# A change to a kernel

A Trainium2 kernel in raw Bass. Each change is traced through the code before it is run; then its result is given, and at the end why.

## The inputs

The reference program's inputs, by name, type and shape:

~~~text
x: float32 [64, 64, 128]
ctx_1024: float32 [64, 64, 128]
L0_xattn_Wq: float32 [128, 1024]
L0_xattn_Wk: float32 [128, 1024]
L0_xattn_Wv: float32 [128, 1024]
L0_xattn_Wo: float32 [1024, 128]
L0_ffn_scale: float32 [128]
L0_ffn_centroids: float32 [8, 128]
L0_ffn_up_w: float32 [8, 128, 512]
L0_ffn_down_w: float32 [8, 256, 128]
~~~

## The kernel

This version passes the check below. Parts that the changes do not touch are left out, as marked.

~~~python
from contextlib import ExitStack
import concourse.bass as bass
from concourse import mybir
F32 = mybir.dt.float32
F32R = mybir.dt.float32r
BF16 = mybir.dt.bfloat16
U32 = mybir.dt.uint32
I32 = mybir.dt.int32
ALU = mybir.AluOpType
ACT = mybir.ActivationFunctionType
AX_X = mybir.AxisListType.X
P = 128
D = 128
SEQ = 64
TOKENS = 4096
HEADS = 16
HD = 64
TILES = TOKENS // P
TPG = 4
GROUPS = TILES // TPG
GT = TPG * P
HALF = HEADS // 2 * SEQ
BLK = 32
NBLK = HEADS * SEQ // BLK
# ... lines 25 to 27 left out
EXPERTS = 8
HID = 256
ROW = 2 * D + 4
ID_AT = 2 * D
REGION = TOKENS + P
# ... lines 33 to 39 stand in the diff
    ctx_v = ctx.rearrange("(g t p) d -> g p t d", t=TPG, p=P)
    ctxt_v = ctx_t.rearrange("d (g n) -> g d n", g=GROUPS)
    table = nc.dram_tensor("sorted_rows", (EXPERTS * REGION + FT * P, ROW), F32)
    with ExitStack() as es:
        def sb(name, shape, dt=F32):
            return es.enter_context(nc.sbuf_tensor(name, shape, dt))
        def sem(name):
# ... lines 47 to 55 stand in the diff
        m_sb = sb("m_sb", [P, HEADS, D])
        upw = sb("upw", [P, EXPERTS * 2 * HID])
        downw = sb("downw", [P, EXPERTS * 2 * D])
        scale_b = sb("scale_b", [P, D])
        centT = sb("centT", [P, EXPERTS])
# ... lines 61 to 67 left out
        blk_r = sb("blk_r", [P, P], F32R)
# ... lines 69 to 76 left out
        ctxN = sb("ctxN", [P, 2, TPG, D])
# ... lines 78 to 84 left out
        gq = sb("gq", [P, 2, HEADS, GT])
        turned = sb("turned", [P, 2 * HALF])
        turned_p = sb("turned_p", [P, 2 * HALF])
# ... lines 88 to 91 left out
        max_rows = sb("max_rows", [P, 2, 2 * HALF], BF16)
        probs = sb("probs", [P, 2, 2 * HALF])
# ... lines 94 to 98 left out
        inv_rows = sb("inv_rows", [P, 2, 2 * HALF], F32R)
        ut = sb("ut", [P, 2, HEADS, P])
        weights = ut[:].rearrange("p a (b h) d -> p (a b) h d", b=2)
# ... lines 102 to 122 left out
        place = sb("place", [P, TPG, EXPERTS])
# ... lines 124 to 145 left out
        room = gq[:, 0].rearrange("p h n -> p (h n)")
# ... lines 147 to 161 left out
        xres_in = sem("xres_in")
        ctxT_in = sem("ctxT_in")
        ctxN_in = sem("ctxN_in")
# ... lines 165 to 180 left out
        xT_hi_out = sem("xT_hi_out")
        xT_lo_out = sem("xT_lo_out")
        g_ready = sem("g_ready")
        g_out = sem("g_out")
# ... lines 185 to 188 left out
        exp_done = sem("exp_done")
        inv_found = sem("inv_found")
        inv_spread = sem("inv_spread")
        inv_ready = sem("inv_ready")
        probs_ready = sem("probs_ready")
        u_ready = sem("u_ready")
        u_out = sem("u_out")
        y_ready = sem("y_ready")
        x2_done = sem("x2_done")
        xl_done = sem("xl_done")
        base_done = sem("base_done")
# ... lines 200 to 203 left out
        dots_taken = sem("dots_taken")
        onehot_done = sem("onehot_done")
        ranks_ready = sem("ranks_ready")
        ranks_taken = sem("ranks_taken")
# ... lines 208 to 218 left out
        act_done = sem("act_done")
        actT_ready = sem("actT_ready")
        actT_out = sem("actT_out")
        down_ready = sem("down_ready")
        fout_done = sem("fout_done")
# ... lines 224 to 230 stand in the diff
                    group(1 + k + 2 * i, (1 + k) % 2, True, True)
            group(GROUPS - 1, (GROUPS - 1) % 2, True, False)
        def ffn_pairs(eng, pair):
            for k in range(0, FB, 2):
                pair(k, k, 0, k)
            with eng.Fori(1, FT // FB) as i:
# ... lines 237 to 242 left out
        class Chain:
            def __init__(self, eng, sem):
                self.eng, self.sem, self.base, self.n = eng, sem, 0, 0
            def mark(self, ins):
                ins.then_inc(self.sem, 1)
                self.n += 1
            def wait(self):
                self.eng.wait_ge(self.sem, self.base + self.n)
            def then(self, ins):
                self.mark(ins)
                self.wait()
# ... lines 254 to 261 left out
        def _(sp):
# ... lines 263 to 268 left out
            sp.dma_start(ctxN[:, 0], ctx_v[0]).then_inc(ctxN_in, 16)
            sp.dma_start(xres[:, 0], x_v[0]).then_inc(xres_in, 16)
            sp.dma_start(scale_b[:], scale.to_broadcast([P, D])).then_inc(small_in, 16)
# ... lines 272 to 276 left out
            def group(g, par, has_prev, has_next):
                if not has_next:
# ... lines 279 to 282 left out
                if has_prev:
                    sp.wait_ge(x2_done, TPG * g)
                sp.dma_start(ctxT[:, 1 - par, :], ctxt_v[g + 1]).then_inc(ctxT_in, 16)
                sp.wait_ge(ctxN_in, 16 * (g + 1))
                sp.dma_start(ctxN[:, 1 - par], ctx_v[g + 1]).then_inc(ctxN_in, 16)
                sp.wait_ge(xres_in, 16 * (g + 1))
                sp.dma_start(xres[:, 1 - par], x_v[g + 1]).then_inc(xres_in, 16)
            groups(sp, group)
            sp.wait_ge(tiles_found, 1)
            sp.wait_ge(padded, 16 * EXPERTS)
            sp.wait_ge(scattered, 16 * (TILES + 1))
# ... lines 294 to 302 left out
        def _(pool):
# ... lines 304 to 311 left out
            seq.wait()
            seq.mark(nc.gpsimd.affine_select(out=ident[:], in_=ident[:], compare_op=ALU.not_equal, fill=1.0,
                                             base=0, pattern=[[-1, P]], channel_multiplier=1))
            for q in range(P // BLK):
                seq.then(nc.gpsimd.affine_select(out=id32f[:], in_=id32f[:], compare_op=ALU.not_equal, fill=1.0,
                                                 base=-BLK * q, pattern=[[-1, BLK]], channel_multiplier=1))
            for q in range(P // SEQ):
                seq.then(nc.gpsimd.memset(blk_f[q * SEQ:(q + 1) * SEQ, q * SEQ:(q + 1) * SEQ], 1.0))
            seq.mark(nc.gpsimd.iota(expert_m8[:], pattern=[[1, EXPERTS]], base=-EXPERTS, channel_multiplier=0,
                                    allow_small_or_imprecise_dtypes=True))
            seq.mark(nc.gpsimd.iota(region_of[:], pattern=[[REGION, EXPERTS]], base=0, channel_multiplier=0,
                                    allow_small_or_imprecise_dtypes=True))
            seq.mark(nc.gpsimd.iota(token_f[:], pattern=[[P, TPG]], base=0, channel_multiplier=1,
                                    allow_small_or_imprecise_dtypes=True))
            seq.mark(nc.gpsimd.iota(part_f[:], pattern=[[0, 1]], base=0, channel_multiplier=1,
                                    allow_small_or_imprecise_dtypes=True))
            seq.mark(nc.gpsimd.iota(tile_no[:], pattern=[[1, FT]], base=0, channel_multiplier=0,
                                    allow_small_or_imprecise_dtypes=True))
            seq.mark(nc.gpsimd.iota(pad_row[:, ID_AT:ID_AT + 1].bitcast(I32), pattern=[[0, 1]], base=NO_TOKEN,
                                    channel_multiplier=0))
            seq.mark(nc.gpsimd.memset(upto[:], 1.0))
            seq.mark(nc.gpsimd.memset(before_b[:], 1.0))
            seq.wait()
            seq.mark(nc.gpsimd.affine_select(out=upto[:], in_=upto[:], compare_op=ALU.is_ge, fill=0.0, base=0,
                                             pattern=[[1, EXPERTS], [-1, EXPERTS]], channel_multiplier=0))
            seq.mark(nc.gpsimd.affine_select(out=before_b[:], in_=before_b[:], compare_op=ALU.is_gt, fill=0.0,
                                             base=0, pattern=[[1, P]], channel_multiplier=-1))
            seq.wait()
            nc.gpsimd.memset(power[:], -0.5).then_inc(consts_made, 1)
            nc.gpsimd.memset(seen[:], 0.0).then_inc(consts_made, 1)
            pool.dma_start(table[EXPERTS * REGION:, :].rearrange("(t p) r -> p t r", p=P),
                           pad_row[:].unsqueeze(1).to_broadcast([P, FT, ROW])).then_inc(scattered, 16)
# ... lines 344 to 353 left out
            def spread_max(s, par):
                pool.wait_ge(max_found, 3 * (s + 1))
                if not (isinstance(s, int) and s < 2):
                    pool.wait_ge(shifted, s - 1)
                nc.gpsimd.tensor_tensor(
                    max_rows[:, par].rearrange("p (b j) -> p b j", j=BLK),
                    neg_max[:, par].unsqueeze(2).to_broadcast([P, NBLK, BLK]),
                    id32b[:].unsqueeze(1).to_broadcast([P, NBLK, BLK]), ALU.mult).then_inc(max_spread, 1)
# ... lines 362 to 368 stand in the diff
                    id32f[:].unsqueeze(1).to_broadcast([P, NBLK, BLK]), ALU.mult).then_inc(inv_spread, 1)
            def residual(g, par):
                pool.wait_ge(xl_done, TPG * (g + 1))
                nc.gpsimd.tensor_tensor(rows[:, par, :, D:2 * D], x2[:], xl[:], ALU.add).then_inc(base_done, 1)
                nc.gpsimd.tensor_copy(rows[:, par, :, ID_AT:ID_AT + 1].bitcast(U32),
                                      token_f[:].unsqueeze(2)).then_inc(base_done, 1)
                pool.wait_ge(base_done, 3 * g + 2)
                settle_p(0)
                nc.gpsimd.tensor_scalar(token_f[:], token_f[:], float(GT), None, ALU.add).then_inc(base_done, 1)
            def scatter(g, par):
                pool.wait_ge(place_done, g + 1)
                pool.wait_ge(xn_done, TPG * (g + 1))
                pool.wait_ge(base_done, 3 * (g + 1))
# ... lines 382 to 385 left out
                        in_=rows[:, par, t, :], in_offset=None).then_inc(scattered, 16)
            def group(g, par, has_prev, has_next):
                for t in range(TPG):
                    s = TPG * g + t
                    if t == 0 and has_next:
# ... lines 391 to 399 stand in the diff
                        scatter(g - 1, 1 - par)
            root_x(0)
            groups(pool, group)
            spread_inv(TILES - 1, 1)
            last = GROUPS - 1
# ... lines 405 to 427 left out
        def _(pe):
            mm = nc.tensor.matmul
            pe.wait_ge(weights_in, 64)
            for n, (left, right) in enumerate(((wqT, wkT), (wvT, wo_sb))):
                for q in range(HEADS // 4):
                    for h in (4 * q, 4 * q + 2, 4 * q + 1, 4 * q + 3):
                        r = HD * (h % 2)
                        b = banks[4 * n + 2 * (q % 2) + h % 2]
# ... lines 436 to 438 left out
                        last = mm(b[:, at:at + D], left[r:r + HD, h // 2, :], right[r:r + HD, h // 2, :],
# ... lines 440 to 444 left out
            mm(MISC[:, 0:EXPERTS], ones_f[:], cent_sq[:], start=True, stop=True).then_inc(norm_ready, 1)
            def turn_x(g):
                pe.wait_ge(ln1_done, TPG * (g + 1))
                for t in range(TPG):
                    last = nc.tensor.transpose(MISC[:, t * P:(t + 1) * P], xln[:, t, :], ident[:])
# ... lines 450 to 456 stand in the diff
                    for b in range(2):
                        last = mm(S_BANK[t % 2][half][b * SEQ:(b + 1) * SEQ, :],
                                  ctxT[:, par, t * P + b * SEQ:t * P + (b + 1) * SEQ],
                                  gq[:, par, 8 * half:8 * half + 8, t * P + b * SEQ:t * P + (b + 1) * SEQ],
                                  start=True, stop=True, skip_group_check=True)
                last.then_inc(scores_ready, 1)
            def shift(s, b):
                pe.wait_ge(max_spread, s + 1)
                for half in range(2):
# ... lines 466 to 492 stand in the diff
                    last = nc.tensor.transpose(MISC[:, t * P:(t + 1) * P], rows[:, par, t, 0:D], ident[:])
                last.then_inc(xnT_ready, 1)
            def dots(g):
                pe.wait_ge(xnT_out, g + 1)
                for t in range(TPG):
                    last = mm(MISC[:, t * EXPERTS:(t + 1) * EXPERTS], xnT[:, t * P:(t + 1) * P], centT[:],
                              start=True, stop=True)
                last.then_inc(dots_ready, 1)
            def ranks(g):
                pe.wait_ge(onehot_done, g + 1)
                n = TPG * EXPERTS
                mm(MISC[:, 0:n], before_b[:], onehot[:].rearrange("p t e -> p (t e)"), start=True, stop=False)
                mm(MISC[:, 0:n], ones_b[:], earlier[:].rearrange("p t e -> p (t e)"),
                   start=False, stop=True).then_inc(ranks_ready, 1)
            pe.wait_ge(norm_taken, 1)
            turn_x(0)
            pe.wait_ge(a_split, HEADS // 2)
# ... lines 510 to 598 stand in the diff
            pe.wait_ge(dots_taken, last + 1)
            ranks(last)
            pe.wait_ge(ranks_taken, last + 1)
            mm(MISC[:, 0:EXPERTS], ones_b[:], seen[:], start=True, stop=True).then_inc(counts_ready, 1)
            pe.wait_ge(tiles_found, 1)
            pe.wait_ge(ffn_in, 32)
            def pair(j, k, turn, static):
# ... lines 606 to 612 left out
                for n in range(2):
                    mm(UP_BANK[n][:, :], fxT[:, n * P:(n + 1) * P], upw[:, bass.ds(e[n] * (2 * HID), 2 * HID)],
# ... lines 615 to 621 left out
                for n in range(2):
# ... lines 623 to 625 left out
                    for c in range(2):
                        last = mm(DOWN_BANK[n][:, 0:D], actT[:, n, c * P:(c + 1) * P],
# ... lines 628 to 631 left out
        def _(sc):
            copy = nc.scalar.copy
            for n in range(2):
                for q in range(HEADS // 4):
                    sc.wait_ge(fold_ready, 4 * n + q + 1)
                    for r in range(2):
                        b = banks[4 * n + 2 * (q % 2) + r]
                        src = b[:, 0:2 * D].rearrange("p (k d) -> p k d", k=2)
                        if n == 0:
                            copy(a_hi[:, 4 * q + r:4 * q + r + 3:2, :], src).then_inc(a_split, 1)
                        else:
                            copy(m_sb[:, 4 * q + r:4 * q + r + 3:2, :], src).then_inc(m_copied, 1)
            def turned_x(g):
                sc.wait_ge(xT_ready, g + 1)
# ... lines 646 to 667 stand in the diff
            turned_x(0)
            for h in range(HEADS):
                queries_out(0, h, 0)
# ... lines 671 to 693 stand in the diff
                copy(fxT[:], TURN_BANK[:, 0:2 * P]).then_inc(fxT_out, 1)
                for n in range(2):
                    sc.wait_ge(up_ready, j + n + 1)
                    nc.scalar.activation(gate[:, n, :], UP_BANK[n][:, HID:2 * HID], ACT.Silu).then_inc(gated, 1)
                for n in range(2):
                    sc.wait_ge(actT_ready, j + n + 1)
                    copy(actT[:, n, :], ACT_BANK[n][:, 0:HID]).then_inc(actT_out, 1)
            ffn_pairs(sc, pair)
        @block.vector
        def _(dve):
# ... lines 704 to 708 left out
            seq.mark(v.tensor_copy(id32b[:], id32f[:]))
            seq.mark(v.tensor_copy(blk_b[:], blk_f[:]))
            seq.mark(v.tensor_copy(blk_r[:], blk_f[:]))
            seq.mark(v.tensor_copy(ones_b[:], ones_f[:]))
            seq.wait()
# ... lines 714 to 716 left out
            def statistics(src, stats, mv):
                for t in range(TPG):
                    seq.mark(v.bn_stats(stats[:, t, :], src[:, t, :]))
                seq.wait()
                settle_v()
                for t in range(TPG):
                    seq.mark(v.bn_aggr(mv[:, t, :], stats[:, t, :]))
                seq.wait()
# ... lines 725 to 728 left out
            def norm_x(g):
                dve.wait_ge(rstd1_done, g + 1)
                if not (isinstance(g, int) and g == 0):
# ... lines 732 to 735 left out
            def split_x(g):
                dve.wait_ge(xT_hi_out, g + 1)
                v.tensor_tensor(xT_lo[:], MISC[:], xT_hi[:].bitcast(F32), ALU.subtract).then_inc(xT_lo_out, 1)
            def across_halves(dst, src):
                for q in range(P // BLK):
                    seq.mark(v.tensor_copy(dst[q * BLK:(q + 1) * BLK, :], src[(q ^ 1) * BLK:((q ^ 1) + 1) * BLK, :]))
                seq.wait()
            def maxima(s, b):
                dve.wait_ge(scores_ready, s + 1)
                for half in range(2):
                    seq.mark(v.transpose(turned[:, half * HALF:(half + 1) * HALF], S_BANK[b][half][:]))
                seq.wait()
                seq.then(v.tensor_reduce(key_max[:], turned[:].rearrange("p (b k) -> p b k", k=BLK), AX_X, ALU.max))
                across_halves(key_max2, key_max)
                seq.then(v.tensor_tensor(top[:], key_max[:], key_max2[:], ALU.max))
                if not (isinstance(s, int) and s < 2):
                    dve.wait_ge(max_spread, s - 1)
                v.tensor_scalar(neg_max[:, b], top[:], -1.0, None, ALU.mult).then_inc(max_found, 1)
                dve.wait_ge(max_found, 3 * s + 1)
                for q in (1, 3):
                    r = slice(q * BLK, (q + 1) * BLK)
# ... lines 757 to 764 stand in the diff
                if not (isinstance(s, int) and s < 2):
                    dve.wait_ge(inv_spread, s - 1)
                seq.then(v.reciprocal(inv[:, b], total[:]))
                seq.then(v.tensor_copy(inv_hi[:], inv[:, b]))
                for q in (1, 3):
                    r = slice(q * BLK, (q + 1) * BLK)
# ... lines 771 to 787 stand in the diff
                statistics(x2, stats2, mv2)
                var = mv2[:, :, 1]
                seq.then(v.tensor_scalar(spread2[:, 0, :], var, LN_EPS, None, ALU.add))
                seq.then(v.reciprocal(var_inv[:], spread2[:, 0, :]))
                seq.then(v.tensor_tensor(var_inv[:], var, var_inv[:], ALU.mult))
                v.tensor_scalar(spread2[:, 1, :], var_inv[:], RMS_EPS, None, ALU.add).then_inc(spread2_done, 1)
            def norm_x2(g, par):
# ... lines 795 to 802 left out
                                           in1=scale_b[:], op0=ALU.mult, op1=ALU.mult).then_inc(xn_done, 1)
                dve.wait_ge(xn_done, TPG * (g + 1))
                for t in range(TPG):
                    seq.mark(v.tensor_tensor_reduce(square[:, t, :], rows[:, par, t, 0:D], rows[:, par, t, 0:D], 1.0, 0.0,
                                                    ALU.mult, ALU.add, norm2[:, t:t + 1]))
# ... lines 808 to 820 stand in the diff
                                         ALU.is_le))
                seq.then(v.tensor_tensor(cand[:], cand[:], experts(expert_m8[:]), ALU.mult))
                seq.then(v.tensor_reduce(chosen[:], cand[:], AX_X, ALU.min))
                seq.then(v.tensor_tensor(onehot[:], experts(expert_m8[:]),
                                         chosen[:].unsqueeze(2).to_broadcast([P, TPG, EXPERTS]), ALU.is_equal))
                seq.then(v.tensor_copy(earlier[:, 0, :], seen[:]))
                for t in range(1, TPG):
                    seq.then(v.tensor_tensor(earlier[:, t, :], earlier[:, t - 1, :], onehot[:, t - 1, :], ALU.add))
                v.tensor_tensor(seen[:], earlier[:, TPG - 1, :], onehot[:, TPG - 1, :],
                                ALU.add).then_inc(onehot_done, 1)
            def places(g, par):
                dve.wait_ge(ranks_ready, g + 1)
                v.tensor_tensor(place[:], MISC[:, 0:TPG * EXPERTS].rearrange("p (t e) -> p t e", e=EXPERTS),
                                region_of[:].unsqueeze(1).to_broadcast([P, TPG, EXPERTS]),
                                ALU.add).then_inc(ranks_taken, 1)
                dve.wait_ge(ranks_taken, g + 1)
                seq.then(v.tensor_tensor(place[:], place[:], onehot[:], ALU.mult))
                seq.then(v.tensor_reduce(place_f[:], place[:], AX_X, ALU.add))
                v.tensor_copy(place_u[:, par, :], place_f[:]).then_inc(place_done, 1)
            for q in range(HEADS // 4):
                dve.wait_ge(a_split, 2 * q + 2)
                for r in range(2):
                    b = banks[2 * (q % 2) + r]
                    v.tensor_tensor(a_lo[:, 4 * q + r:4 * q + r + 3:2, :],
                                    b[:, 0:2 * D].rearrange("p (k d) -> p k d", k=2),
                                    a_hi[:, 4 * q + r:4 * q + r + 3:2, :].bitcast(F32),
                                    ALU.subtract).then_inc(a_rest, 1)
            measure_x(0)
            norm_x(0)
# ... lines 850 to 884 stand in the diff
            with dve.Fori(0, LOOPS) as i:
                seq.loop(i, DVE_PER_TURN)
                for k in range(2):
                    group(1 + k + 2 * i, (1 + k) % 2, True, True)
# ... lines 889 to 902 stand in the diff
            seq.then(v.tensor_copy(count[:], MISC[:, 0:EXPERTS]))
            seq.mark(v.tensor_tensor(pad_at[:], count[:], region_of[:], ALU.add))
            seq.then(v.tensor_scalar(count_i[:], count[:], float(P - 1), None, ALU.add))
            seq.mark(v.tensor_scalar(count_i[:], count_i[:], P.bit_length() - 1, None, ALU.logical_shift_right))
            seq.wait()
            v.tensor_scalar(pad_u[:], pad_at[:], part_f[:, 0:1], None, ALU.add).then_inc(pads_found, 1)
            seq.then(v.tensor_copy(ntile[:], count_i[:]))
            seq.then(v.tensor_tensor(upto[:], upto[:], ntile[:].unsqueeze(1).to_broadcast([P, EXPERTS, EXPERTS]),
                                     ALU.mult))
            seq.then(v.tensor_reduce(cumul[:], upto[:], AX_X, ALU.add))
            seq.then(v.tensor_tensor(done[:], tile_no[:].unsqueeze(2).to_broadcast([P, FT, EXPERTS]),
                                     cumul[:].unsqueeze(1).to_broadcast([P, FT, EXPERTS]), ALU.is_ge))
            seq.mark(v.tensor_reduce(tile_e[:], done[:], AX_X, ALU.add))
            seq.then(v.tensor_tensor(done_n[:], done[:], ntile[:].unsqueeze(1).to_broadcast([P, FT, EXPERTS]),
                                     ALU.mult))
            seq.then(v.tensor_reduce(tile_b[:], done_n[:], AX_X, ALU.add))
            seq.then(v.tensor_tensor(tile_b[:], tile_no[:], tile_b[:], ALU.subtract))
            seq.mark(v.tensor_scalar(tile_r[:], tile_e[:], float(REGION), None, ALU.mult))
            seq.then(v.tensor_scalar(tile_e[:], tile_e[:], float(EXPERTS - 1), None, ALU.min))
            seq.then(v.scalar_tensor_tensor(out=tile_r[:], in0=tile_b[:], scalar=float(P), in1=tile_r[:],
                                            op0=ALU.mult, op1=ALU.add))
            seq.mark(v.tensor_copy(t_expert[:], tile_e[:]))
            seq.then(v.tensor_copy(t_row[:], tile_r[:]))
            v.memset(spare_v[:], 0.0).then_inc(tiles_found, 1)
            def pair(j, k, turn, static):
                for n in range(2):
                    dve.wait_ge(gated, j + n + 1)
                    v.tensor_tensor(act[:, n, :], gate[:, n, :], UP_BANK[n][:, 0:HID], ALU.mult).then_inc(act_done, 1)
                for n in range(2):
                    dve.wait_ge(down_ready, j + n + 1)
# ... lines 933 to 939 stand in the diff
    from concourse import bacc
    from concourse.bass_utils import run_bass_kernel_spmd
    def lay(a):
        return np.ascontiguousarray(a)
# ... lines 944 to 963 left out
    return r.results[0]["out"].reshape(TOKENS // SEQ, SEQ, D)
~~~

## The check

Each version is built for the chip and then run in the instruction-level simulator with its race detector on. The run must end, and the outputs must be finite and agree with the reference within bounds. A version can fail by a data race, a semaphore race, a deadlock, NaN or inf, wrong values, a read of memory that it has not written, or a refusal by the build. The simulator fills memory that was never written with NaN and refuses most reads of bytes that still belong to an earlier tile.

## Change 1, to the kernel above

~~~diff
--- before.py
+++ after.py
@@ -33,7 +33,8 @@
 NO_TOKEN = 1 << 20
 FT = 40
 FB = 8
-HEADS_AT = {0: ([], []), 1: ([0, 1, 2], [3, 4, 5]), 2: ([6, 7, 8], [9, 10, 11]), 3: ([12], [13, 14, 15])}
+HEADS_AT = [[[], [], [], []], [[0], [1, 2], [3, 4], [5]], [[6], [7, 8], [9], [10]], [[11], [12, 13], [14], [15]]]
+MISC_HEADS = (1, 3, 5, 6, 8, 10, 11, 13, 15)
 LOOPS = (GROUPS - 2) // 2
 def xattn_ffn(nc, x, ctx, ctx_t, wq_t, wk_t, wv_t, wo, scale, cent_t, up_w, down_w, out):
     x_v = x.rearrange("(g t p) d -> g p t d", t=TPG, p=P)
@@ -47,9 +48,8 @@
             return es.enter_context(nc.semaphore(name))
         banks = [es.enter_context(nc.psum_tensor(f"bank{i}", [P, 512], F32)) for i in range(8)]
         S_BANK = [banks[0:2], banks[2:4]]
-        G_BANK = banks[4:6]
         Y_BANK, MISC = banks[4], banks[5]
-        U_BANK = banks[6:8]
+        U_BANK, R_BANK = banks[6], banks[7]
         TURN_BANK, UP_BANK, ACT_BANK, DOWN_BANK = banks[0], banks[2:4], banks[4:6], banks[6:8]
         a_hi = sb("a_hi", [P, HEADS, D], F32R)
         a_lo = sb("a_lo", [P, HEADS, D], F32R)
@@ -224,7 +224,9 @@
         settled = sem("settled")
         stored = [sem(f"out{k}_stored") for k in range(FB)]
         block = es.enter_context(nc.Block())
-        def groups(eng, group, per_group=None):
+        def g_bank(h):
+            return MISC if h in MISC_HEADS else Y_BANK
+        def groups(eng, group):
             group(0, 0, False, True)
             with eng.Fori(0, LOOPS) as i:
                 for k in range(2):
@@ -362,7 +364,7 @@
             def spread_inv(s, par):
                 pool.wait_ge(inv_found, 2 * (s + 1))
                 if not (isinstance(s, int) and s < 2):
-                    pool.wait_ge(inv_ready, s - 1)
+                    pool.wait_ge(inv_ready, 2 * (s - 1))
                 nc.gpsimd.tensor_tensor(
                     inv_rows[:, par].rearrange("p (b j) -> p b j", j=BLK),
                     inv[:, par].unsqueeze(2).to_broadcast([P, NBLK, BLK]),
@@ -391,9 +393,9 @@
                         root_x(g + 1)
                     if t == 2 and has_prev:
                         root_x2(g - 1)
-                    spread_max(s, t % 2)
                     if t >= 1 or has_prev:
                         spread_inv(s - 1, (t + 1) % 2)
+                    spread_max(s, t % 2)
                     if t == 2 and has_prev:
                         residual(g - 1, 1 - par)
                     if t == 3 and has_prev:
@@ -450,7 +452,7 @@
                 last.then_inc(xT_ready, 1)
             def queries(g, h, par):
                 for n, (a, b) in enumerate(((a_hi, xT_hi), (a_lo, xT_hi), (a_hi, xT_lo))):
-                    last = mm(G_BANK[h % 2][:, :], a[:, h, :], b[:], start=(n == 0), stop=(n == 2))
+                    last = mm(g_bank(h)[:, :], a[:, h, :], b[:], start=(n == 0), stop=(n == 2))
                 last.then_inc(g_ready, 1)
             def scores(s, t, par):
                 for half in range(2):
@@ -466,27 +468,28 @@
                     last = mm(S_BANK[b][half][:, :], blk_b[:], max_rows[:, b, half * HALF:(half + 1) * HALF],
                               start=False, stop=True, skip_group_check=True)
                 last.then_inc(shifted, 1)
-            def spread(s, b):
-                pe.wait_ge(inv_spread, s + 1)
-                for half in range(2):
-                    last = mm(S_BANK[b][half][:, :], blk_r[:], inv_rows[:, b, half * HALF:(half + 1) * HALF],
-                              start=True, stop=True)
-                last.then_inc(inv_ready, 1)
-            def values(s, t, par, b2):
-                pe.wait_ge(probs_ready, 2 * (s + 1))
-                for b in range(2):
-                    for half in range(2):
-                        n = 2 * b + half
-                        if not (isinstance(s, int) and s == 0 and n < 2):
-                            pe.wait_ge(u_out, 4 * s + n - 1)
-                        mm(U_BANK[half][:, :], ctxN[b * SEQ:(b + 1) * SEQ, par, t, :],
-                           probs[b * SEQ:(b + 1) * SEQ, b2, half * HALF:(half + 1) * HALF],
-                           start=True, stop=True).then_inc(u_ready, 1)
-            def project(s, b2):
-                pe.wait_ge(u_out, 4 * (s + 1))
-                for h in range(HEADS):
+            def spread(s, b, half):
+                if half == 0:
+                    pe.wait_ge(inv_spread, s + 1)
+                else:
+                    pe.wait_ge(probs_ready, 2 * s + 1)
+                mm(R_BANK[:, :], blk_r[:], inv_rows[:, b, half * HALF:(half + 1) * HALF],
+                   start=True, stop=True).then_inc(inv_ready, 1)
+            def values(s, t, par, b2, n):
+                half, b = n // 2, n % 2
+                if b == 0:
+                    pe.wait_ge(probs_ready, 2 * s + half + 1)
+                if n:
+                    pe.wait_ge(u_out, 4 * s + n)
+                mm(U_BANK[:, :], ctxN[b * SEQ:(b + 1) * SEQ, par, t, :],
+                   probs[b * SEQ:(b + 1) * SEQ, b2, half * HALF:(half + 1) * HALF],
+                   start=True, stop=True).then_inc(u_ready, 1)
+            def project(s, b2, half):
+                pe.wait_ge(u_out, 4 * s + 2 * (half + 1))
+                for h in range(HEADS // 2 * half, HEADS // 2 * (half + 1)):
                     last = mm(Y_BANK[:, 0:D], ut[:, b2, h, :], m_sb[:, h, :], start=(h == 0), stop=(h == HEADS - 1))
-                last.then_inc(y_ready, 1)
+                if half:
+                    last.then_inc(y_ready, 1)
             def turn_normed(g, par):
                 pe.wait_ge(xn_done, TPG * (g + 1))
                 for t in range(TPG):
@@ -510,89 +513,95 @@
             pe.wait_ge(xT_hi_out, 1)
             pe.wait_ge(xT_lo_out, 1)
             for h in range(HEADS):
-                if h >= 2:
-                    pe.wait_ge(g_out, h - 1)
+                before = [k for k in range(h) if g_bank(k) is g_bank(h)]
+                if before:
+                    pe.wait_ge(g_out, before[-1] + 1)
                 queries(0, h, 0)
             pe.wait_ge(ctxT_in, 16)
             pe.wait_ge(ctxN_in, 16)
+            def heads_at(g, par, has_prev, t, place):
+                for h in HEADS_AT[t][place]:
+                    bank = g_bank(h)
+                    if t == 1 and h == 0:
+                        pe.wait_ge(xT_hi_out, g + 2)
+                        pe.wait_ge(xT_lo_out, g + 2)
+                    before = [k for k in range(h) if g_bank(k) is bank]
+                    if bank is Y_BANK and not any(k in sum(HEADS_AT[t], []) for k in before):
+                        if t == 3 or has_prev:
+                            pe.wait_ge(x2_done, TPG * g + t - 2)
+                    if t == 3 and bank is MISC and h == HEADS_AT[t][0][0] and has_prev:
+                        pe.wait_ge(dots_taken, g)
+                    elif before:
+                        pe.wait_ge(g_out, HEADS * (g + 1) + before[-1] + 1)
+                    queries(g + 1, h, 1 - par)
+            def last_in(bank, t):
+                return max(h for h in sum(HEADS_AT[t], []) if g_bank(h) is bank)
             def group(g, par, has_prev, has_next):
                 for t in range(TPG):
                     s = TPG * g + t
-                    before, after = HEADS_AT[t] if has_next else ([], [])
-                    if t == 3 and has_prev:
-                        dots(g - 1)
                     if t == 0:
                         pe.wait_ge(g_out, HEADS * (g + 1))
                         pe.wait_ge(ctxT_in, 16 * (g + 1))
+                    if t == 3 and has_prev:
+                        dots(g - 1)
                     if t >= 2 or has_prev:
-                        pe.wait_ge(probs_ready, 2 * (s - 1))
+                        pe.wait_ge(exp_done, 2 * (s - 1))
                     scores(s, t, par)
+                    tv, pv = (t - 2, par) if t >= 2 else (t + 2, 1 - par)
+                    if t >= 2 or has_prev:
+                        spread(s - 2, t % 2, 0)
+                    if has_next:
+                        heads_at(g, par, has_prev, t, 0)
                     if t >= 1 or has_prev:
                         shift(s - 1, (t + 1) % 2)
-                    if t == 1 and has_next:
-                        pe.wait_ge(xT_hi_out, g + 2)
-                        pe.wait_ge(xT_lo_out, g + 2)
-                    for h in before:
-                        heads_out(g, t, h, before, has_prev)
-                        queries(g + 1, h, 1 - par)
-                    if t == 2 and not has_prev:
-                        pe.wait_ge(ctxN_in, 16)
+                    if t >= 2 or has_prev:
+                        spread(s - 2, t % 2, 1)
+                        if t == 2:
+                            pe.wait_ge(ctxN_in, 16 * (g + 1))
+                        values(s - 2, tv, pv, t % 2, 0)
+                    if has_next:
+                        heads_at(g, par, has_prev, t, 1)
+                    if t >= 2 or has_prev:
+                        values(s - 2, tv, pv, t % 2, 1)
+                    if has_next:
+                        heads_at(g, par, has_prev, t, 2)
+                    if t >= 2 or has_prev:
+                        values(s - 2, tv, pv, t % 2, 2)
+                        if has_next and HEADS_AT[t][0]:
+                            pe.wait_ge(g_out, HEADS * (g + 1) + last_in(Y_BANK, t) + 1)
+                        elif not (isinstance(g, int) and s <= 2):
+                            pe.wait_ge(x2_done, s - 2)
+                        project(s - 2, t % 2, 0)
+                        values(s - 2, tv, pv, t % 2, 3)
+                    if has_next:
+                        heads_at(g, par, has_prev, t, 3)
+                    if t == 0 and has_next:
+                        turn_x(g + 1)
+                    if t >= 2 or has_prev:
+                        project(s - 2, t % 2, 1)
                     if t == 2 and has_prev:
-                        pe.wait_ge(ctxN_in, 16 * (g + 1))
-                    if t >= 2:
-                        values(s - 2, t - 2, par, t % 2)
-                    elif has_prev:
-                        values(s - 2, t + 2, 1 - par, t % 2)
-                    for h in after:
-                        heads_out(g, t, h, before, has_prev)
-                        queries(g + 1, h, 1 - par)
-                    if t >= 1 or has_prev:
-                        spread(s - 1, (t + 1) % 2)
+                        if has_next:
+                            pe.wait_ge(g_out, HEADS * (g + 1) + last_in(MISC, t) + 1)
+                        turn_normed(g - 1, 1 - par)
                     if t == 3 and has_prev:
                         if has_next:
-                            pe.wait_ge(g_out, HEADS * (g + 2))
+                            pe.wait_ge(g_out, HEADS * (g + 1) + last_in(MISC, t) + 1)
                         else:
                             pe.wait_ge(dots_taken, g)
                         ranks(g - 1)
-                    if t >= 2 or has_prev:
-                        if before:
-                            pe.wait_ge(g_out, HEADS * (g + 1) + max(h for h in before + after if h % 2 == 0) + 1)
-                        if not (isinstance(g, int) and s <= 2):
-                            pe.wait_ge(x2_done, s - 2)
-                        project(s - 2, t % 2)
-                    if t == 0 and has_next:
-                        if has_prev:
-                            pe.wait_ge(g_out, HEADS * (g + 1))
-                        turn_x(g + 1)
-                    if t == 2 and has_prev:
-                        if has_next:
-                            pe.wait_ge(g_out, HEADS * (g + 1) + 12)
-                        else:
-                            pe.wait_ge(ranks_taken, g - 1)
-                        turn_normed(g - 1, 1 - par)
-            def heads_out(g, t, h, before, has_prev):
-                first = h in HEADS_AT[t][0][:2] if h % 2 == 0 else h == min(k for k in sum(HEADS_AT[t], []) if k % 2)
-                if not first:
-                    pe.wait_ge(g_out, HEADS * (g + 1) + h - 1)
-                elif h % 2 == 0:
-                    if t == 3 or has_prev:
-                        pe.wait_ge(x2_done, TPG * g + t - 2)
-                    pe.wait_ge(g_out, HEADS * (g + 1) + h - 1)
-                elif t == 2:
-                    pe.wait_ge(g_out, HEADS * (g + 1) + h - 1)
-                elif t == 3 and has_prev:
-                    pe.wait_ge(dots_taken, g)
             groups(pe, group)
-            s = TILES
             last = GROUPS - 1
-            shift(s - 1, 1)
-            values(s - 2, 2, last % 2, 0)
-            spread(s - 1, 1)
-            pe.wait_ge(x2_done, s - 2)
-            project(s - 2, 0)
-            values(s - 1, 3, last % 2, 1)
-            pe.wait_ge(x2_done, s - 1)
-            project(s - 1, 1)
+            for s in (TILES, TILES + 1):
+                spread(s - 2, s % 2, 0)
+                if s == TILES:
+                    shift(s - 1, 1)
+                spread(s - 2, s % 2, 1)
+                for n in range(3):
+                    values(s - 2, TPG + s - 2 - TILES, last % 2, s % 2, n)
+                pe.wait_ge(x2_done, s - 2)
+                project(s - 2, s % 2, 0)
+                values(s - 2, TPG + s - 2 - TILES, last % 2, s % 2, 3)
+                project(s - 2, s % 2, 1)
             pe.wait_ge(ranks_taken, last)
             turn_normed(last, last % 2)
             dots(last)
@@ -646,22 +655,19 @@
                 copy(xT_hi[:], MISC[:]).then_inc(xT_hi_out, 1)
             def queries_out(g, h, par):
                 sc.wait_ge(g_ready, HEADS * g + h + 1)
-                copy(gq[:, par, h, :], G_BANK[h % 2][:]).then_inc(g_out, 1)
+                copy(gq[:, par, h, :], g_bank(h)[:]).then_inc(g_out, 1)
             def exps(s, b):
                 sc.wait_ge(shifted, s + 1)
-                if not (isinstance(s, int) and s < 2):
-                    sc.wait_ge(u_ready, 4 * (s - 1))
                 for half in range(2):
                     nc.scalar.activation(probs[:, b, half * HALF:(half + 1) * HALF], S_BANK[b][half][:],
                                          ACT.Exp, scale=SCORE_SCALE).then_inc(exp_done, 1)
-            def values_out(s, b2):
-                if not (isinstance(s, int) and s < 2):
+            def values_out(s, b2, n):
+                half, b = n // 2, n % 2
+                if n == 0 and not (isinstance(s, int) and s < 2):
                     sc.wait_ge(y_ready, s - 1)
-                for b in range(2):
-                    for half in range(2):
-                        sc.wait_ge(u_ready, 4 * s + 2 * b + half + 1)
-                        copy(ut[:, b2, 8 * half:8 * half + 8, b * SEQ:(b + 1) * SEQ],
-                             U_BANK[half][:].rearrange("p (h q) -> p h q", q=SEQ)).then_inc(u_out, 1)
+                sc.wait_ge(u_ready, 4 * s + n + 1)
+                copy(ut[:, b2, 8 * half:8 * half + 8, b * SEQ:(b + 1) * SEQ],
+                     U_BANK[:].rearrange("p (h q) -> p h q", q=SEQ)).then_inc(u_out, 1)
             def normed_out(g):
                 sc.wait_ge(xnT_ready, g + 1)
                 copy(xnT[:], MISC[:]).then_inc(xnT_out, 1)
@@ -671,23 +677,32 @@
             def group(g, par, has_prev, has_next):
                 for t in range(TPG):
                     s = TPG * g + t
-                    before, after = HEADS_AT[t] if has_next else ([], [])
+                    valued = t >= 2 or has_prev
+                    def heads(place):
+                        for h in HEADS_AT[t][place] if has_next else []:
+                            queries_out(g + 1, h, 1 - par)
+                    heads(0)
                     if t >= 1 or has_prev:
                         exps(s - 1, (t + 1) % 2)
-                    for h in before:
-                        queries_out(g + 1, h, 1 - par)
-                    if t >= 2 or has_prev:
-                        values_out(s - 2, t % 2)
-                    for h in after:
-                        queries_out(g + 1, h, 1 - par)
+                    if valued:
+                        values_out(s - 2, t % 2, 0)
+                    heads(1)
+                    if valued:
+                        values_out(s - 2, t % 2, 1)
+                    heads(2)
+                    if valued:
+                        values_out(s - 2, t % 2, 2)
+                        values_out(s - 2, t % 2, 3)
+                    heads(3)
                     if t == 0 and has_next:
                         turned_x(g + 1)
                     if t == 2 and has_prev:
                         normed_out(g - 1)
             groups(sc, group)
             exps(TILES - 1, 1)
-            values_out(TILES - 2, 0)
-            values_out(TILES - 1, 1)
+            for s in (TILES - 2, TILES - 1):
+                for n in range(4):
+                    values_out(s, s % 2, n)
             normed_out(GROUPS - 1)
             def pair(j, k, turn, static):
                 sc.wait_ge(fxT_ready, FB // 2 * turn + k // 2 + 1)
@@ -757,8 +772,11 @@
                     v.scalar_tensor_tensor(out=neg_max[r, b], in0=top[r, :], scalar=-1.0, in1=neg_max[r, b],
                                            op0=ALU.mult, op1=ALU.subtract).then_inc(max_found, 1)
             def sums(s, b):
-                dve.wait_ge(exp_done, 2 * (s + 1))
-                seq.then(v.transpose(turned_p[:], probs[:, b, :]))
+                for half in range(2):
+                    dve.wait_ge(exp_done, 2 * s + half + 1)
+                    r = slice(half * HALF, (half + 1) * HALF)
+                    seq.mark(v.transpose(turned_p[:, r], probs[:, b, r]))
+                seq.wait()
                 seq.then(v.tensor_reduce(key_sum[:], turned_p[:].rearrange("p (b k) -> p b k", k=BLK), AX_X, ALU.add))
                 across_halves(key_sum2, key_sum)
                 seq.then(v.tensor_tensor(total[:], key_sum[:], key_sum2[:], ALU.add))
@@ -771,17 +789,17 @@
                     v.tensor_tensor(inv[r, b], inv[r, b], inv_hi[r, :].bitcast(F32),
                                     ALU.subtract).then_inc(inv_found, 1)
             def normalise(s, b):
-                dve.wait_ge(inv_ready, s + 1)
                 for half in range(2):
+                    dve.wait_ge(inv_ready, 2 * s + half + 1)
                     r = slice(half * HALF, (half + 1) * HALF)
-                    v.tensor_tensor(probs[:, b, r], probs[:, b, r], S_BANK[b][half][:],
+                    v.tensor_tensor(probs[:, b, r], probs[:, b, r], R_BANK[:],
                                     ALU.mult).then_inc(probs_ready, 1)
-            def add_residual(s, t, par):
+            def add_residual(s, g, t, par):
                 dve.wait_ge(y_ready, s + 1)
                 if t == 0:
                     if not (isinstance(s, int) and s == 0):
-                        dve.wait_ge(base_done, 3 * div4(s))
-                dve.wait_ge(xres_in, 16 * (div4(s - t) + 1))
+                        dve.wait_ge(base_done, 3 * g)
+                    dve.wait_ge(xres_in, 16 * (g + 1))
                 v.tensor_tensor(x2[:, t, :], Y_BANK[:, 0:D], xres[:, par, t, :], ALU.add).then_inc(x2_done, 1)
             def measure_x2(g):
                 dve.wait_ge(x2_done, TPG * (g + 1))
@@ -808,13 +826,14 @@
                 seq.wait()
                 seq.then(v.tensor_tensor(norms[:], norm2[:].unsqueeze(2).to_broadcast([P, TPG, EXPERTS]),
                                          cent_norm[:].unsqueeze(1).to_broadcast([P, TPG, EXPERTS]), ALU.add))
-            def choose(g):
-                def experts(ap):
-                    return ap.unsqueeze(1).to_broadcast([P, TPG, EXPERTS])
+            def take_dots(g):
                 dve.wait_ge(dots_ready, g + 1)
                 v.scalar_tensor_tensor(out=dist[:].rearrange("p t e -> p (t e)"), in0=MISC[:, 0:TPG * EXPERTS],
                                        scalar=-2.0, in1=norms[:].rearrange("p t e -> p (t e)"), op0=ALU.mult,
                                        op1=ALU.add).then_inc(dots_taken, 1)
+            def choose(g):
+                def experts(ap):
+                    return ap.unsqueeze(1).to_broadcast([P, TPG, EXPERTS])
                 dve.wait_ge(dots_taken, g + 1)
                 seq.then(v.tensor_reduce(least[:], dist[:], AX_X, ALU.min))
                 seq.then(v.tensor_tensor(cand[:], dist[:], least[:].unsqueeze(2).to_broadcast([P, TPG, EXPERTS]),
@@ -850,35 +869,32 @@
             dve.wait_ge(norm_ready, 1)
             v.tensor_copy(cent_norm[:], MISC[:, 0:EXPERTS]).then_inc(norm_taken, 1)
             split_x(0)
-            group_of = {}
-            def div4(s):
-                return group_of["g"] if True else s
             def group(g, par, has_prev, has_next):
                 for t in range(TPG):
                     s = TPG * g + t
+                    if t == 3:
+                        add_residual(s - 3, g, 0, par)
+                    elif has_prev:
+                        add_residual(s - 3, g - 1, t + 1, 1 - par)
                     if t == 1 and has_next:
                         split_x(g + 1)
-                    if t == 3:
-                        group_of["g"] = g
-                        add_residual(s - 3, 0, par)
-                    elif has_prev:
-                        group_of["g"] = g - 1
-                        add_residual(s - 3, t + 1, 1 - par)
                     if t == 3 and has_prev:
-                        choose(g - 1)
+                        take_dots(g - 1)
+                    if t >= 2 or has_prev:
+                        normalise(s - 2, t % 2)
                     if t == 0 and has_next:
                         measure_x(g + 1)
                     if t == 2 and has_prev:
                         measure_x2(g - 1)
-                    maxima(s, t % 2)
+                    if t == 3 and has_prev:
+                        choose(g - 1)
+                    if t >= 1 or has_prev:
+                        sums(s - 1, (t + 1) % 2)
                     if t == 0 and has_next:
                         norm_x(g + 1)
-                    if t >= 1 or has_prev:
-                        sums(s - 1, (t + 1) % 2)
                     if t == 2 and has_prev:
                         norm_x2(g - 1, 1 - par)
-                    if t >= 1 or has_prev:
-                        normalise(s - 1, (t + 1) % 2)
+                    maxima(s, t % 2)
                     if t == 3 and has_prev:
                         places(g - 1, 1 - par)
             group(0, 0, False, True)
@@ -889,14 +905,15 @@
                 seq.end_loop(LOOPS)
             last = GROUPS - 1
             group(last, last % 2, True, False)
-            group_of["g"] = last
-            add_residual(TILES - 3, 1, last % 2)
+            add_residual(TILES - 3, last, 1, last % 2)
+            normalise(TILES - 2, 0)
             sums(TILES - 1, 1)
+            add_residual(TILES - 2, last, 2, last % 2)
             normalise(TILES - 1, 1)
-            add_residual(TILES - 2, 2, last % 2)
-            add_residual(TILES - 1, 3, last % 2)
+            add_residual(TILES - 1, last, 3, last % 2)
             measure_x2(last)
             norm_x2(last, last % 2)
+            take_dots(last)
             choose(last)
             places(last, last % 2)
             dve.wait_ge(counts_ready, 1)
@@ -933,7 +950,7 @@
                     v.tensor_tensor(fout[:, k + n, :], DOWN_BANK[n][:, 0:D], frow[:, k + n, D:2 * D],
                                     ALU.add).then_inc(fout_done, 1)
             ffn_pairs(dve, pair)
-DVE_PER_TURN = 206
+DVE_PER_TURN = 214
 def kernel(x, ctx_1024, L0_xattn_Wq, L0_xattn_Wk, L0_xattn_Wv, L0_xattn_Wo, L0_ffn_scale, L0_ffn_centroids,
            L0_ffn_up_w, L0_ffn_down_w):
     import numpy as np
~~~

### Trace

Step 1. Hunks in order.
- `HEADS_AT` becomes four places per tile; `MISC_HEADS` is new.
- `G_BANK` goes. `U_BANK` is bank 6 alone, `R_BANK` is bank 7, and `g_bank` maps heads to MISC (bank 5) or Y (bank 4).
- Pool: `spread_inv` waits `inv_ready` at 2*(s-1) and runs before `spread_max`.
- PE: `spread`, `values` and `project` are split by half or n; the group body and tail are rewritten and `heads_out` goes.
- ACT: `exps` loses its `u_ready` wait; `values_out` goes per n.
- DVE: `sums` by half; `normalise` reads `R_BANK`; `add_residual` takes g; `take_dots` is split from `choose`; the order changes; `DVE_PER_TURN` goes from 206 to 214.

Step 2. Chain constant. `sums` had one mark for `turned_p` and now has two. Two groups of four tiles give 8 calls per turn, and 206 + 8 = 214. `take_dots` carries no mark, as before, and moving calls leaves the count alone. The constant agrees.

Step 3. R_BANK. `spread(s,b,0)` waits only `inv_spread`. Could it overwrite what `normalise(s-1)` half 1 still reads? On PE, `values(s-1, n=2)` came earlier and waited `probs_ready` at 2(s-1)+2 = 2s, which is that read. Half 1 waits `probs_ready` 2s+1, the read of half 0. `normalise` waits `inv_ready` 2s+1, then 2s+2, matching one increment per matmul. The first use, s=0 in tile 2, follows ACT's fold copies: PE has waited `g_out`, which ACT raises after them. No two engines meet in bank 7.

Step 4. U_BANK. n=1..3 wait `u_out` 4s+n, so the previous copy is out. n=0 has no wait of its own, but `project(s-1, ., 1)` waited `u_out` 4(s-1)+4 = 4s. Both sides map half = n//2, b = n%2, and `values_out` writes `ut` heads 8*half onward at columns b*64. `project` half 0 waits 4s+2, covering n=0 and n=1, which are heads 0-7; half 1 waits 4s+4. `ut[b2]` reuse waits `y_ready` s-1 at n=0, and `y_ready` is raised only by half 1.

Step 5. The removed `u_ready` wait in `exps`. `exps(s-1)` in tile s rewrites the `probs` slot read by `values(s-3)`. In tile s-1 ACT ran `values_out(s-3, ., 3)`, waiting `u_ready` 4(s-3)+4 = 4(s-2), the old threshold exactly. That line closes it.

Step 6. S banks. `scores(s)` waits `exp_done` 2(s-1), the end of `exps(s-2)`. `maxima(s-2)` reached PE through `max_spread` before `shift(s-2)`. `normalise` no longer reads S. `shift` accumulates with start=False on bits set by `scores`, and no other matmul now enters that bank between them.

Step 7. Bank 4 (heads 0,2,4,7,9,12,14). Middle group g:
- t=1 head 0 waits `x2_done` 4g-1, the read of `project(4g-2)` from t=0.
- t=2 head 7 waits 4g, for `project(4g-1)`.
- t=3 head 12 waits 4g+1, for `project(4g)`.
Later heads wait `g_out` for the previous head of the bank: head 2 for 16(g+1)+1, head 14 for +13. Before `project`, `last_in(Y_BANK,t)` is 4, 9, 14, all issued by place 2. Could a head clear the open accumulation between half 0 and half 1? Place 3 holds 5, 10, 15, all MISC. At t=0 and in the last group the wait is `x2_done` s-2, for `project(s-3)`. For g=0, head 7 follows no project, and head 12 waits `x2_done` 1.

Step 8. Bank 5. Head 1 has no earlier head in the bank, but head 0 waited `xT_hi_out` and `xT_lo_out` g+2, both readers of the turned x. Head 6 waits for head 5, and head 8 for 6. `turn_normed` waits for head 10, `dots` waits `xnT_out` g, head 11 waits `dots_taken` g, head 13 waits for 11, 15 for 13, and `ranks` for 15. For g=0, head 11 takes the `elif` and waits for head 10. `turn_x(g+1)` lost its repeated `g_out` wait, but t=0 begins with the same one.

Step 9. The removed `ranks_taken` wait in the last group's `turn_normed(g-1)`. `places(g-2)` reads MISC on DVE, which waits `ranks_taken` before going on to `norm_x2(g-1)`; that raises `xn_done` 4g, awaited by `turn_normed`. `turn_x` rests likewise on `ln1_done`; its increment lies in left-out lines of `norm_x`, which follows `places` on DVE.

Step 10. Is there a cycle? Tile s:
- PE: scores(s), spread(s-2,0), heads 0, shift(s-1), spread(s-2,1), values.
- DVE: add_residual(s-3), normalise(s-2), sums(s-1), maxima(s).
- Pool: spread_inv(s-1), spread_max(s).
Half 0 needs `inv_spread` s-1 from Pool's tile s-1. `shift(s-1)` needs `max_spread` s, also from tile s-1. `sums(s-1)` needs ACT's exps, after `shift(s-1)` and place 0. Pool's new order follows DVE's new order, sums before maxima.

At t=1 PE's place 0 waits `xT_lo_out`; DVE runs `split_x` after `add_residual(4g-2)`, whose project ended t=0. At t=0 `measure_x` precedes `sums`, so Pool's `root_x` is fed before `spread_inv`, and `norm_x` comes later. PE's `turn_x` needs only that. At t=2 `measure_x2`, `root_x2` and `norm_x2` line up before `maxima`, and `residual` follows `spread_max(s)`. At t=3 `take_dots` precedes `normalise`, and PE issues `dots` first. ACT and PE interleave heads and n=0..3 identically: n=3 before place 3 on both.

Step 11. Remaining data. `inv_rows` reuse: 2(s-1) is both halves of `spread(s-2)`. `xres_in` is now awaited only at t=0 of each group; the same DVE queue does the later tiles' reads, and SP refills that slot only after `x2_done` covers them. The `ctxN_in` wait at t=2 precedes `values(4g)`. Initial heads wait for the same bank's predecessor, for example head 6 on `g_out` 6.

Step 12. Tail. s=32: spread(30,0), shift(31), spread(30,1), values tile 2, `x2_done` 30, project. s=33: slot 1, tile 3, `x2_done` 31. DVE runs add(29), normalise(30), sums(31), add(30), normalise(31), add(31), so each wait is fed. ACT copies four n for each.

Step 13. Weighing. No fault is found. The riskiest new access is the single `R_BANK` shared by consecutive tiles, closed by `pe.wait_ge(probs_ready, 2 * s + half + 1)` in `values` n=2 before the next `spread`. Residual risk lies in left-out waits of `norm_x` and `norm_x2` under the new order. The forecast is a pass.

Verdict before the run: it passes the check (chance of passing: 86 in 100).

### Result

The version passed the check.

## Why change 1 passed

A near version deadlocked:

~~~text
DeadlockException: Deadlock detected!
simulate(): machine quiescent with 15 timeline(s) still parked — deadlock:
  Core 0: PE waits for DVE, DVE waits for PE.
  The program has branches, so an instruction said to be still to come may never run.
  Core 0: PE is stuck at I-1490 (Matmult, kernel.py:455): dots_taken (Sem146) is 0 and must be >= 1. DVE I-4109 (TensorScalarPtr, kernel.py:833) would add 1, but comes 1 instruction after I-4107, where DVE is stuck; 3 more instructions would add to it.
  Core 0: DVE is stuck at I-4107 (TensorTensor, kernel.py:795): inv_ready (Sem134) is 11 and must be >= 12. PE I-1223 (Matmult, kernel.py:476) adds 1 on each pass of its loo
~~~

From that version to this one:

~~~diff
--- before.py
+++ after.py
@@ -827,11 +827,12 @@
                 seq.then(v.tensor_tensor(norms[:], norm2[:].unsqueeze(2).to_broadcast([P, TPG, EXPERTS]),
                                          cent_norm[:].unsqueeze(1).to_broadcast([P, TPG, EXPERTS]), ALU.add))
-            def choose(g):
-                def experts(ap):
-                    return ap.unsqueeze(1).to_broadcast([P, TPG, EXPERTS])
+            def take_dots(g):
                 dve.wait_ge(dots_ready, g + 1)
                 v.scalar_tensor_tensor(out=dist[:].rearrange("p t e -> p (t e)"), in0=MISC[:, 0:TPG * EXPERTS],
                                        scalar=-2.0, in1=norms[:].rearrange("p t e -> p (t e)"), op0=ALU.mult,
                                        op1=ALU.add).then_inc(dots_taken, 1)
+            def choose(g):
+                def experts(ap):
+                    return ap.unsqueeze(1).to_broadcast([P, TPG, EXPERTS])
                 dve.wait_ge(dots_taken, g + 1)
                 seq.then(v.tensor_reduce(least[:], dist[:], AX_X, ALU.min))
@@ -878,4 +879,6 @@
                     if t == 1 and has_next:
                         split_x(g + 1)
+                    if t == 3 and has_prev:
+                        take_dots(g - 1)
                     if t >= 2 or has_prev:
                         normalise(s - 2, t % 2)
@@ -911,4 +914,5 @@
             measure_x2(last)
             norm_x2(last, last % 2)
+            take_dots(last)
             choose(last)
             places(last, last % 2)
~~~

The tightest place is tile t=3. PE issues `dots(g - 1)`, then `spread(s - 2, t % 2, 0)`, then head 11, the first MISC head, behind `pe.wait_ge(dots_taken, g)`. Only after that does it reach `spread(s - 2, t % 2, 1)`, which gives the second `inv_ready`. DVE's `normalise(s - 2)` needs both increments. DVE must therefore give `dots_taken` before it enters `normalise`. In this version `take_dots(g - 1)` stands ahead of `normalise(s - 2, t % 2)` and does so. Its own `dots_ready` wait is met by `dots`, which PE issues before either spread.

In the near version the `dots_taken` increment sat inside `choose`, which the loop calls after `normalise`. Its message fits g=1, s=7: `normalise(5)` half 1 waits for 2*5+2 = 12 and `inv_ready` is 11. PE I-1490 waits for `dots_taken` >= 1 and sees 0, while DVE I-4109, which would add it, comes after the stuck I-4107. Moving the increment ahead breaks that cycle. The rule comes from the code, through in-order issue on each engine and two crossed waits, and the message confirms it.

On a chip. No chip run of this version is shown, and a pass in the simulator leaves that open.

The trace in hindsight. Step 10 decided it with "At t=3 `take_dots` precedes `normalise`, and PE issues `dots` first", together with step 8's "head 11 waits `dots_taken` g". The two were never joined: step 10's list puts "heads 0" between the two halves of `spread`, but no step says that head 11 with its `dots_taken` wait is in that place at t=3, so the reason why the order matters is missing, and step 13 ranked `R_BANK` above it. The recount of 206 + 8 = 214, of the bank 4 and bank 5 waits and of the tail agrees with the code. Step 9 rested on left-out lines of `norm_x`, and step 13 kept doubt about `norm_x2`; the pass settles both for the simulator only.

To carry over. When a stage is split into halves and other work that waits on a second engine is placed between them, check that this engine gives that increment before its own wait for the second half.
